# Three-layer attention block with a recurrent cell and a mixture of experts

A Trainium2 kernel in raw Bass, and a series of changes to it. Each change is traced through the code, then its result is given.

The kernel runs three layers one after another over B items: two masked cross-attention layers (the first with a gated recurrent cell) and a self-attention layer with eight experts. Each layer is a software pipeline in which a step handles item `m` for the softmax, `n = m + 1` for projections, `l = m - 1` for output, `r = m - 2` for the recurrence and `p = m + 2` for normalisation. PE writes the PSUM banks of `work`, `dense` and `score`; Activation and DVE read them, Pool does masks, powers and many loads, and SP does stores and further loads. Every engine runs its own instruction stream, and semaphores order them, among them the `Signal`s with per-item counts. Precise products use a high and a low part of each operand, such as `khl[:, 0]` written by Activation's `high` and `khl[:, 1]` written by DVE's `low`.

## The inputs

The reference program's inputs, by name, type and shape:

~~~text
x: float32 [32, 256, 256]
ctx_1024: float32 [32, 120, 256]
fside_BxSxS2_0: float32 [32, 256, 120]
mask_Bx1xSxS2_ik1: int32 [32, 1, 256, 120]
mask_BxSxS2_ik1: int32 [32, 256, 120]
g_xattn: float32 [2]
g_ffn: float32 [2]
L0_xattn_wq: float32 [256, 256]
L0_xattn_wk: float32 [256, 256]
L0_xattn_wv: float32 [256, 256]
L0_xattn_wo: float32 [256, 256]
L0_xattn_bq: float32 [256]
L0_xattn_bk: float32 [256]
L0_xattn_bv: float32 [256]
L0_xattn_bo: float32 [256]
L0_ffn_wf: float32 [256, 256]
L0_ffn_uf: float32 [256, 256]
L0_ffn_bf: float32 [256]
L0_ffn_wi: float32 [256, 256]
L0_ffn_ui: float32 [256, 256]
L0_ffn_bi: float32 [256]
L0_ffn_wc: float32 [256, 256]
L0_ffn_uc: float32 [256, 256]
L0_ffn_bc: float32 [256]
L0_ffn_wo: float32 [256, 256]
L0_ffn_uo: float32 [256, 256]
L0_ffn_bo: float32 [256]
L0_ffn_in_c: float32 [256]
L1_xattn_wq_k: float32 [256, 256]
L1_xattn_wq_b: float32 [256]
L1_xattn_wk_k: float32 [256, 256]
L1_xattn_wk_b: float32 [256]
L1_xattn_wv_k: float32 [256, 256]
L1_xattn_wv_b: float32 [256]
L1_xattn_wo_k: float32 [256, 256]
L1_xattn_wo_b: float32 [256]
L1_ffn_W_qkv: float32 [256, 768]
L1_ffn_b_qkv: float32 [768]
L1_ffn_W_gate: float32 [256, 8]
L1_ffn_b_gate: float32 [8]
L1_ffn_W_experts: float32 [8, 256, 256]
L1_ffn_b_experts: float32 [8, 256]
~~~

## The kernel

This version passes the check below. Parts that the changes do not touch are left out, as marked.

~~~python
from contextlib import ExitStack
import numpy as np
import concourse.bass as bass
from concourse import mybir
F32 = mybir.dt.float32
F32R = mybir.dt.float32r
BF16 = mybir.dt.bfloat16
I32 = mybir.dt.int32
ALU = mybir.AluOpType
ACT = mybir.ActivationFunctionType
AX = mybir.AxisListType
P = 128
D = 256
KT = D // P
S = 256
QT = S // P
S2 = 120
H = 16
HD = D // H
PAIRS = H // 2
VW = 32
E = 8
SCALE = HD ** -0.5
CLIP = 100.0 / SCALE
MASKED = 998244352.0 / SCALE
EPS = 1e-5
LINKS = 160
# ... lines 28 to 33 left out
    def at(self, L, n, k=None):
        if isinstance(n, int) and n < 0:
            return self.start[L]
        return self.start[L] + n * self.per[L] + (self.per[L] if k is None else k)
# ... lines 38 to 40 left out
    def step(self, base):
        self.base, self.k = base, 0
# ... lines 43 to 46 left out
    def at(self, k=None):
        return self.base * LINKS + (self.k if k is None else k)
# ... lines 49 to 51 left out
def flamingo_block(nc, io, out, B):
    ctx = ExitStack()
    with ctx:
        def sb(name, shape, dt=F32):
            return ctx.enter_context(nc.sbuf_tensor(name, shape, dt))
        def sem(name):
            return ctx.enter_context(nc.semaphore(name))
        def signal(name, *per):
            return Signal(sem(name), per, B)
        x1_d = nc.dram_tensor("x1_d", [B, S, D], F32, kind="Internal").ap()
        hx_d = nc.dram_tensor("hx_d", [B, S, D], F32, kind="Internal").ap()
        x2_d = nc.dram_tensor("x2_d", [B, S, D], F32, kind="Internal").ap()
        x3_d = nc.dram_tensor("x3_d", [B, S, D], F32, kind="Internal").ap()
        q_d = [nc.dram_tensor(f"q_d{L}", [B, 2, D, S], F32, kind="Internal").ap() for L in range(3)]
        k_d = [nc.dram_tensor(f"k_d{L}", [B, 2, D, S2 if L < 2 else S], F32, kind="Internal").ap() for L in range(3)]
# ... lines 67 to 87 left out
        NEXP = KT * E * D
        NSPLIT = max(len(split_w) * KT * D, NEXP + 3 * KT * D + KT * E)
# ... lines 90 to 119 left out
        STACK = 3 * HD * 2
        SHIFTED = STACK + 4
# ... lines 122 to 132 left out
        NPR = 4
# ... lines 134 to 162 left out
        def bank(name, n=1):
            return ctx.enter_context(nc.psum_tensor(name, [P, n, 512], F32))
# ... lines 165 to 168 left out
        NU = [PAIRS, PAIRS, 2 * PAIRS]
# ... lines 170 to 259 left out
        KQ = [S2, S2, P]
        KN = [S2, S2, S]
        def tokens(ap):
            return ap.rearrange("(t p) d -> p t d", p=P)
        FIRST = [4, 2, 2]
        STEPS = B + 4
        def steps(eng, L, body):
            def step(t, slot):
                def within(b):
                    return b if not isinstance(b, int) or 0 <= b < B else None
                body(slot, within(t), within(t + 1), within(t - 1), within(t - 2) if L == 0 else None, within(t + 2),
                     t + L * STEPS + 2)
# ... lines 272 to 292 left out
        NREADY = 6
        stage = [probs[:].rearrange("p a b -> p (a b)"), by_layer[:, 0:4].rearrange("p a b -> p (a b)")]
        NW = KT * D
# ... lines 296 to 310 left out
        loaded = [sum(16 * len(r[0]) for _, r in numbered[i % 2:i + 1:2]) for i in range(len(numbered))]
        def load_rounds(eng, L, only=None):
            for i, (of, (loads, _)) in enumerate(numbered):
                if of != L:
                    continue
                if i >= 2:
                    eng.wait_ge(stage_used, i - 1)
                for at, n, src in loads:
                    dst = stage[i % 2][:, at:at + n]
                    if len(src.shape) == 3:
                        dst = dst.rearrange("p (k o) -> p k o", k=src.shape[1])
                    eng.dma_start(dst, src).then_inc(stage_in[i % 2], 16)
# ... lines 323 to 353 left out
            def body(L, slot, m, n, l, r, p):
                if n is not None:
                    for part, ready in ((0, qh_ready), (1, ql_ready)):
                        store_parts(L, n, part, qhl, ready, q_d[L], S)
                if L == 2 and m is not None:
                    move_shifts(2, slot, m)
                if n is not None:
                    for part, ready in ((0, kh_ready), (1, kl_ready)):
                        store_parts(L, n, part, khl, ready, k_d[L], KN[L])
                    load_stacks(L, 1 - slot, n)
                if L == 1 and p is not None:
                    sp.wait_ge(x2_ready.sem, x2_ready.at(1, p))
                    sp.dma_start(tokens(x2_d[p]), x2[:]).then_inc(x2_stored.sem, 16)
                if l is not None:
                    store_y(L, l)
                if r is not None:
                    sp.wait_ge(hx_ready.sem, hx_ready.at(0, r))
                    sp.dma_start(tokens(hx_d[r]), hx[:]).then_inc(hx_stored.sem, 16)
# ... lines 372 to 381 left out
        def _(pool):
# ... lines 383 to 399 left out
            def load_mask(L, n):
# ... lines 401 to 403 left out
                pool.dma_start(mask_i[:], io[f"mask{L}"][n].rearrange("(t p) k -> p t k", p=P))\
                    .then_inc(mask_loaded.sem, 16)
                pool.dma_start(mask_ti[0:S2, :], io[f"mask{L}_t"][n]).then_inc(mask_loaded.sem, 16)
            def recur(r):
                done = recur_done
# ... lines 409 to 452 left out
            def body(L, slot, m, n, l, r, p, ahead):
                if L == 2 and m is not None:
                    first_experts(slot, m)
                if L == 1 and p is not None:
                    before_tanh(p)
                if L < 2 and n is not None:
                    pool.wait_ge(mask_loaded.sem, mask_loaded.at(L, n))
                    pool.sem_inc(passed, 1)
                    pool.wait_ge(tops_made.sem, tops_made.at(L, n - 1))
                    pool.sem_inc(passed, 1)
                    pool.tensor_scalar(mask_q[:], mask_i[:], MASKED, -MASKED, ALU.mult, ALU.add)\
                        .then_inc(mask_q_ready.sem, 1)
                if L < 2 and p is not None:
                    load_ctx(L, p)
                if L == 1 and p is not None:
                    after_tanh(p)
                if p is not None:
                    pool.wait_ge(var_ready.sem, var_ready.at(L, p))
                    pool.tensor_tensor(rstd[:], var_eps[:], neg_half[:], ALU.pow).then_inc(rstd_ready.sem, 1)
                if ahead is not None:
                    load_x(L, ahead)
                if L == 0 and l is not None:
                    pool.wait_ge(var1_ready.sem, var1_ready.at(0, l))
                    pool.tensor_tensor(rstd1[:], var_eps1[:], neg_half[:], ALU.pow).then_inc(rstd1_ready.sem, 1)
                if m is not None:
                    pool.wait_ge(y_ready.sem, y_ready.at(L, m - 1))
                    pool.sem_inc(passed, 1)
                    if L == 1:
                        pool.wait_ge(x2_stored.sem, x2_stored.at(1, m))
                        pool.sem_inc(passed, 1)
                    pool.dma_start(x_res[:], tokens([io["x"], x2_d, x3_d][L][m])).then_inc(res_loaded.sem, 16)
                if L == 2 and m is not None:
                    last_experts(slot, m)
                if L == 0 and r is not None:
                    recur(r)
                if L < 2 and n is not None:
                    pool.wait_ge(scores_made.sem, scores_made.at(L, n - 1))
                    pool.sem_inc(passed, 1)
                    pool.tensor_scalar(mask_k[0:S2, :], mask_ti[0:S2, :], MASKED, -MASKED, ALU.mult, ALU.add)\
                        .then_inc(mask_k_ready.sem, 1)
                if L == 1 and n is not None:
                    pool.wait_ge(probs_g_ready.sem, probs_g_ready.at(1, n - 1))
                    pool.sem_inc(passed, 1)
                    pool.dma_start(prob_k[0:S2, :], io["prob_t"][n]).then_inc(prob_loaded.sem, 16)
                if L < 2 and p is not None:
                    load_mask(L, p)
            def step(L, slot, m, n, l, r, p):
                ahead = None if p is None or (isinstance(p, int) and p == B - 1) else p + 1
                body(L, slot, m, n, l, r, p, ahead)
            load_rounds(pool, 0)
            for L in range(3):
                if L == 2:
                    load_rounds(pool, 2)
                load_x(L, 0)
                for t in range(-2, FIRST[L]):
                    step(L, t % 2, *[b if 0 <= b < B else None for b in (t, t + 1, t - 1, t - 2, t + 2)])
                with pool.Fori(FIRST[L], B - 5, 2) as t:
                    step(L, 0, t, t + 1, t - 1, t - 2, t + 2)
                    step(L, 1, t + 1, t + 2, t, t - 1, t + 3)
                for t in range(B - 4, B + 2):
                    step(L, t % 2, *[b if 0 <= b < B else None for b in (t, t + 1, t - 1, t - 2, t + 2)])
                if L < 2:
                    layer_end(pool, L)
        @block.scalar
        def _(act):
# ... lines 518 to 522 left out
            for k in range(KT):
                act.activation(cell[:, k, :], zeros[:], ACT.Identity, bias=col["in_c"][:, k:k + 1])\
                    .then_inc(gates_ready, 1)
            def high(L, n, made, ready, part, bk, b, N):
                act.wait_ge(made.sem, made.at(L, n))
                act.wait_ge(parts_stored.sem, parts_stored.at(L, n - 1))
                for k in range(KT):
                    act.activation(part[:, 0, k, 0:N], work[:, bk, k * S:k * S + N], ACT.Identity,
                                   bias=col[f"{b}{L}"][:, k:k + 1]).then_inc(ready.sem, 1)
            def gate(r, g):
                dst, b, s, bk = ((gf, "bf", 0.5, 1), (gi, "bi", 0.5, 0), (gc, "bc", 1.0, 1))[g]
                act.wait_ge(gate_made.sem, gate_made.at(0, r, g + 1))
                if g == 0:
                    act.wait_ge(cell_ready.sem, cell_ready.at(0, r - 1))
                for k in range(KT):
                    ins = act.activation(dst[:, k, :], dense[:, bk, k * S:(k + 1) * S], ACT.Tanh,
                                         bias=col[b][:, k:k + 1], scale=s)
                ins.then_inc(gate_ready.sem, 1)
# ... lines 541 to 556 left out
            def shifts_turned(L, m):
                act.wait_ge(shift_t_made.sem, shift_t_made.at(L, m))
                if L == 2:
                    act.wait_ge(shift_moved.sem, shift_moved.at(L, m - 1))
                act.activation(shift_t[0:2 * H, :], work[0:2 * H, 1, 0:S], ACT.Copy).then_inc(shift_t_ready.sem, 1)
            def turned_back(L, l):
                act.wait_ge(att_n_made.sem, att_n_made.at(L, l))
                act.activation(att_n[:], work[:, 1, :], ACT.Copy).then_inc(att_n_ready.sem, 1)
            def cross_body(L, slot, m, n, l, r, p):
                if n is not None:
                    act.wait_ge(xt_made.sem, xt_made.at(L, n))
                    act.activation(xt[:], work[:, 0, :], ACT.Copy).then_inc(xt_ready.sem, 1)
                if n is not None:
                    high(L, n, q_made, qh_ready, qhl, 1, "bq", S)
                if r is not None:
                    act.wait_ge(xt1_made.sem, xt1_made.at(0, r))
                    act.activation(xt1[:, 0], dense[:, 0, :], ACT.Copy).then_inc(xt1_ready.sem, 1)
                if n is not None:
                    high(L, n, k_made, kh_ready, khl, 0, "bk", S2)
                if m is not None:
                    shifts_turned(L, m)
                for u in range(8):
                    if m is not None:
                        exponential(L, m, u)
                    if u == 0 and L == 1 and p is not None:
                        act.wait_ge(pre_h.sem, pre_h.at(1, p))
                        act.activation(hx_in[:], hx_in[:], ACT.Tanh).then_inc(tanh_h.sem, 1)
                    if u in (1, 3, 5) and r is not None:
# ... lines 585 to 589 left out
                if m is not None:
                    attended_turned(L, m)
            def expert(slot, m, pair, t):
                act.wait_ge(exp_made.sem, exp_made.at(2, m, 2 * pair + t + 1))
                if pair == 0:
                    act.wait_ge(comb_ready.sem, comb_ready.at(2, m))
                    act.wait_ge(y_ready.sem, y_ready.at(2, m - 2))
                elif pair == 1:
                    act.wait_ge(exp_summed.sem, exp_summed.at(2, m - 1))
                else:
                    act.wait_ge(exp_summed.sem, exp_summed.at(2, m, 2))
                for a in range(2):
                    e = 2 * pair + a
                    dst = acc[slot][a][:, t, :] if pair == 0 else scaled[t if pair == 1 else pair % 2][:, a, :]
                    ins = act.activation(dst, dense[:, t, a * D:(a + 1) * D], ACT.Copy,
                                         scale=comb[:, slot, t, e:e + 1])
                ins.then_inc(exp_scaled.sem, 1)
            def experts_body(L, slot, m, n, l, r, p):
                if n is not None:
                    act.wait_ge(xt_made.sem, xt_made.at(2, n))
                    act.wait_ge(exp_made.sem, exp_made.at(2, n - 2))
                    act.activation(turned_parts[:, 1 - slot, 0], work[:, 0, :], ACT.Copy).then_inc(xt_ready.sem, 1)
                if m is not None:
                    expert(slot, m, 0, 0)
                    expert(slot, m, 0, 1)
                if n is not None:
                    high(2, n, q_made, qh_ready, qhl, 1, "bq", S)
                if m is not None:
                    expert(slot, m, 1, 0)
                if n is not None:
                    high(2, n, k_made, kh_ready, khl, 0, "bk", S)
                if m is not None:
                    expert(slot, m, 1, 1)
                    shifts_turned(2, m)
                for u in range(16):
                    if m is not None:
                        exponential(2, m, u)
                        if u in (3, 11):
                            expert(slot, m, 2 + u // 11, 1)
                    if n is not None and u == 2:
                        act.wait_ge(logits_ready.sem, logits_ready.at(2, n))
                        for t in range(QT):
                            act.activation(ge[:, t, :], lg[:, t, :], ACT.Exp, bias=nmx[:, t:t + 1],
                                           accum_out=gsum[:, t:t + 1]).then_inc(gexp_ready.sem, 1)
                    if n is not None and u == 14:
                        act.wait_ge(comb_t_made.sem, comb_t_made.at(2, n))
                        act.activation(comb_t[:], work[0:E, 1, 0:S], ACT.Copy).then_inc(comb_t_ready.sem, 1)
                if m is not None:
                    attended_turned(2, m)
                if n is not None:
                    act.wait_ge(ebias_made.sem, ebias_made.at(2, n))
                    act.wait_ge(exp_read.sem, exp_read.at(2, n - 1))
                    act.wait_ge(exp_summed.sem, exp_summed.at(2, n - 1))
                    act.activation(ebias, work[:, 1, :], ACT.Copy).then_inc(ebias_ready.sem, 1)
            def body(L, slot, m, n, l, r, p):
                (cross_body if L < 2 else experts_body)(L, slot, m, n, l, r, p)
# ... lines 646 to 650 left out
        def _(dve):
# ... lines 652 to 665 left out
            dve.tensor_copy(nmx[:], zeros[:, 0:QT]).then_inc(const_ready, 1)
            def split_rounds(L):
                for i, (of, (_, (high, low, n))) in enumerate(numbered):
                    if of != L:
# ... lines 670 to 694 left out
            def normal(dst, src, mean_var, scale):
# ... lines 696 to 698 left out
                return ins
            def low(L, n, made, high, ready, part, bk, b, N):
                dve.wait_ge(high.sem, high.at(L, n))
                for k in range(KT):
                    dve.scalar_tensor_tensor(part[:, 1, k, 0:N], work[:, bk, k * S:k * S + N],
                                             col[f"{b}{L}"][:, k:k + 1], part[:, 0, k, 0:N].bitcast(F32),
                                             ALU.add, ALU.subtract).then_inc(ready.sem, 1)
            def queries_low(L, n):
                low(L, n, q_made, qh_ready, ql_ready, qhl, 1, "bq", S)
            def keys_low(L, n):
                low(L, n, k_made, kh_ready, kl_ready, khl, 0, "bk", KN[L])
            def values(L, slot, n):
                dve.wait_ge(v_made.sem, v_made.at(L, n))
                dve.wait_ge(pv_made.sem, pv_made.at(L, n - 2))
                for t in range(1 if L < 2 else 2):
                    ins = dve.tensor_tensor(
                        vx[0:KQ[L], slot, t, :, 0:HD],
                        work[0:KQ[L], 0, t * D:(t + 1) * D].rearrange("p (h d) -> p h d", h=H),
                        row[f"bv{L}"][0:KQ[L], :].rearrange("p (h d) -> p h d", h=H), ALU.add)
                ins.then_inc(v_ready.sem, 1)
            def maximum(L, m, u):
# ... lines 720 to 722 left out
                dve.tensor_reduce(top[:, t, heads * j:heads * (j + 1)],
                                  score[:, u % 2, 0:heads * keys].rearrange("p (h k) -> p h k", h=heads),
                                  AX.X, ALU.max).then_inc(tops_read.sem, 1)
            def shift(L, m):
                dve.wait_ge(tops_read.sem, tops_read.at(L, m))
                if L == 0:
                    link(dve.tensor_scalar(top2[:], top[:], -1.0, CLIP, ALU.mult, ALU.min))
# ... lines 730 to 739 left out
            def clip(m, u):
                dve.wait_ge(raw_made.sem, raw_made.at(0, m, u + 1))
                dve.tensor_scalar(score[0:S2, u % 2, :], score[0:S2, u % 2, :], CLIP, -CLIP,
                                  ALU.min, ALU.max).then_inc(clipped.sem, 1)
            def group(m, u):
# ... lines 745 to 749 left out
                dve.tensor_tensor(probs_g[0:S2, u % NPR, :].rearrange("p (a q) -> p a q", a=2),
                                  probs[0:S2, u % NPR, :].rearrange("p (a q) -> p a q", a=2),
                                  prob_k[0:S2, :].unsqueeze(1).to_broadcast([S2, 2, S]),
                                  ALU.mult).then_inc(probs_g_ready.sem, 1)
            def attended(L, l):
                for t in range(QT):
                    dve.wait_ge(att_made.sem, att_made.at(L, l, t + 1))
                    rows = dense[:, t, :].rearrange("p (h c) -> p h c", h=H)
                    link(dve.reciprocal(rec[:, t, :], rows[:, :, HD]))
                    dve.wait_ge(dve_chain, chain.at())
                    dve.tensor_tensor(att[:, t, :].rearrange("p (h d) -> p h d", h=H), rows[:, :, 0:HD],
                                      rec[:, t, :].unsqueeze(2).to_broadcast([P, H, HD]), ALU.mult)\
                        .then_inc(att_ready.sem, 1)
            def add_bias(L, l):
                dve.wait_ge(y_made.sem, y_made.at(L, l))
                dve.tensor_tensor(y2[:], work[:, 1, :].rearrange("p (t d) -> p t d", t=QT),
                                  row[f"bo{L}"][:].unsqueeze(1).to_broadcast([P, QT, D]), ALU.add)\
                    .then_inc(y_read.sem, 1)
# ... lines 768 to 785 left out
                normal(xn, x2 if L == 1 else x_in, mv, rstd).then_inc(xn_ready.sem, 1)
            def cross_body(L, slot, m, n, l, r, p):
                for u in range(8):
                    if m is not None:
                        maximum(L, m, u)
                    if u == 1 and r is not None:
                        dve.wait_ge(rstd1_ready.sem, rstd1_ready.at(0, r))
                        dve.wait_ge(xt1_made.sem, xt1_made.at(0, r - 1))
                        normal(xn1, y, mv1, rstd1).then_inc(xn1_ready.sem, 1)
                    if u == 3 and l is not None:
                        attended(L, l)
                    if u == 5 and n is not None:
                        queries_low(L, n)
                if m is not None:
                    shift(L, m)
                if r is not None:
                    dve.wait_ge(xt1_ready.sem, xt1_ready.at(0, r))
                    dve.tensor_tensor(xt1[:, 1], dense[:, 0, :].rearrange("p (k t) -> p k t", k=KT),
                                      xt1[:, 0].bitcast(F32), ALU.subtract).then_inc(xt1_low.sem, 1)
                if n is not None:
                    keys_low(L, n)
                if n is not None:
                    values(L, 1 - slot, n)
                for u in range(8):
                    if m is not None:
                        if L == 0:
                            clip(m, u)
                        else:
                            group(m, u)
                    if u == 4 - L and p is not None:
                        stats_of(L, p)
                    if u == 6 and l is not None:
                        add_bias(L, l)
                    if u == 7 and p is not None:
                        normalised(L, p)
                if l is not None:
                    add_rows(L, l)
            def expert(slot, m, pair):
                dve.wait_ge(exp_made.sem, exp_made.at(2, m, 2 * pair + 1))
                dve.wait_ge(exp_summed.sem, exp_summed.at(2, m, 2))
                if pair == 3:
                    dve.wait_ge(exp_read.sem, exp_read.at(2, m, 1))
                for a in range(2):
                    e = 2 * pair + a
                    dst = acc[slot][a][:, 0, :]
                    ins = dve.scalar_tensor_tensor(dst, dense[:, 0, a * D:(a + 1) * D], comb[:, slot, 0, e:e + 1],
                                                   dst, ALU.mult, ALU.add)
                ins.then_inc(exp_read.sem, 1)
# ... lines 834 to 869 left out
            def experts_body(L, slot, m, n, l, r, p):
                other = 1 - slot
                for u in range(16):
                    if m is not None:
                        maximum(2, m, u)
                    if u == 3 and n is not None:
                        dve.wait_ge(xt_ready.sem, xt_ready.at(2, n))
                        dve.tensor_tensor(turned_parts[:, other, 1], work[:, 0, :].rearrange("p (k t) -> p k t", k=KT),
                                          turned_parts[:, other, 0].bitcast(F32), ALU.subtract).then_inc(xt_low.sem, 1)
                    if n is not None and u == 9:
# ... lines 880 to 882 left out
                if n is not None:
                    keys_low(2, n)
                if l is not None:
                    attended(2, l)
                if n is not None:
                    values(2, other, n)
                if n is not None:
                    logits(n)
                if m is not None:
                    expert(slot, m, 2)
                if l is not None:
                    layer_output(other, l)
                if n is not None:
                    combine(other, n)
                if p is not None:
                    stats_of(2, p)
                    normalised(2, p)
                if m is not None:
                    expert(slot, m, 3)
            def body(L, slot, m, n, l, r, p, number):
                chain.step(number)
                (cross_body if L < 2 else experts_body)(L, slot, m, n, l, r, p)
                chain.close()
            for L in range(3):
                if L == 2:
                    split_rounds(2)
                steps(dve, L, lambda slot, m, n, l, r, p, number: body(L, slot, m, n, l, r, p, number))
                if L == 0:
                    dve.memset(k_stack[STACK:STACK + 2, :, :, 0, :].bitcast(F32), 1.0).then_inc(shift_rows_set, 1)
                    dve.memset(k_stack[STACK:SHIFTED, :, :, 1, :].bitcast(F32), 1.0).then_inc(shift_rows_set, 1)
                    dve.wait_ge(shift_rows_set, 2)
                    dve.memset(k_stack[STACK:STACK + 2, :, :, 1, :].bitcast(F32), 0.0).then_inc(shift_rows_set, 1)
                    dve.wait_ge(later_in, 16 * len(later))
                    dve.wait_ge(cell_final, 1)
                    dve.tensor_tensor(cu[:], work[:, 0, :].rearrange("p (t d) -> p t d", t=QT),
                                      row["bo_f"][:].unsqueeze(1).to_broadcast([P, QT, D]), ALU.add)\
                        .then_inc(cu_ready, 1)
# ... lines 920 to 927 left out
        def _(pe):
            pe.wait_ge(first_in, 16 * len(first))
            pe.wait_ge(const_ready, NREADY)
            def mm(dst, lhs, rhs, start=True, stop=True):
                return pe.matmul(dst, lhs, rhs, start=start, stop=stop, skip_group_check=True)
            def mm3(dst, lhs, rhs, start, stop):
                mm(dst, lhs[0], rhs[0], start=start, stop=False)
                mm(dst, lhs[0], rhs[1], start=False, stop=False)
                return mm(dst, lhs[1], rhs[0], start=False, stop=stop)
            def turn(dst, src):
                for t in range(QT):
# ... lines 939 to 948 left out
            def features3(dst, o, weights, rhs):
# ... lines 950 to 954 left out
                return ins
            def rows(dst, lhs, weight, tiles=QT, M=P):
                for t in range(tiles):
                    for k in range(KT):
# ... lines 959 to 966 left out
            def turn_rows(L, n):
                pe.wait_ge(xn_ready.sem, xn_ready.at(L, n))
                pe.wait_ge(v_ready.sem, v_ready.at(L, n - 1))
                turn(work[:, 0, :], xn).then_inc(xt_made.sem, 1)
            def queries(L, n):
                pe.wait_ge(ql_ready.sem, ql_ready.at(L, n - 1))
                pe.wait_ge(xt_ready.sem, xt_ready.at(L, n))
                pe.wait_ge(y_read.sem, y_read.at(L, n - 3))
                features(work[:, 1, :], w[f"wq{L}"], xt, S).then_inc(q_made.sem, 1)
            def keys(L, n):
                pe.wait_ge(xt_ready.sem, xt_ready.at(L, n))
                pe.wait_ge(ctx_loaded.sem, ctx_loaded.at(L, n))
                features(work[:, 0, :], w[f"wk{L}"], ctx_t, S2).then_inc(k_made.sem, 1)
            def queries_half(n, xp, o):
                if o == 0:
# ... lines 982 to 987 left out
            def keys_half(n, xp, o):
# ... lines 989 to 991 left out
                if o == KT - 1:
                    ins.then_inc(k_made.sem, 1)
            def vals(L, n, xp=None):
                pe.wait_ge(kl_ready.sem, kl_ready.at(L, n))
                if L < 2:
                    ins = rows(work[:, 0, :], ctx_t, w[f"wv{L}"], tiles=1, M=S2)
                else:
                    for t in range(QT):
                        ins = rows3(work[:, 0, :], t, xp, ws["wv2"])
                ins.then_inc(v_made.sem, 1)
            def tops(L, slot, m, u):
# ... lines 1003 to 1008 left out
                else:
                    pe.wait_ge(tops_read.sem, tops_read.at(L, m, u - 1))
                if L < 2:
                    t, jj = divmod(u, 4)
# ... lines 1013 to 1035 left out
            def unit(L, u):
                return (u, 0) if L < 2 else (2 * (u // 4) + u % 2, u // 2 % 2)
            def stacked(L, slot, u):
                kq = KQ[L]
                j, kt = unit(L, u)
                depth = SHIFTED if L == 2 else STACK
                for par in range(2):
                    ins = mm(score[0:kq, u % 2, par * S:(par + 1) * S],
                             k_stack[0:depth, slot, j, par, kt * P:kt * P + kq], q_stack[0:depth, slot, j, :],
                             start=par == 0, stop=L == 2)
                return ins
# ... lines 1047 to 1055 left out
            def products(L, slot, m, u):
# ... lines 1057 to 1070 left out
                for h, dst, part, at in heads:
                    p = probs_g if L == 1 else probs
                    ins = mm(dst, vx[0:kq, slot, kt, h, :], p[0:kq, at, part], start=kt == 0, stop=L == 0 or kt == 1)
                if L == 1:
                    for h, dst, part, at in heads:
                        ins = mm(dst, ones_col[0:kq, :], probs[0:kq, at, part], start=False, stop=True)
                ins.then_inc(pv_made.sem, 2)
            def probabilities(L, slot, m, between):
                if m is None:
                    for u in range(NU[L] + 1):
                        between(u)
                    return
                if L < 2:
                    pe.wait_ge(shift_t_ready.sem, shift_t_ready.at(L, m))
                else:
                    pe.wait_ge(shift_moved.sem, shift_moved.at(2, m))
                pe.wait_ge(tops_read.sem, tops_read.at(L, m))
                if L < 2:
                    pe.wait_ge(mask_k_ready.sem, mask_k_ready.at(L, m))
                pe.wait_ge(att_t_ready.sem, att_t_ready.at(L, m - 1))
                if L == 0:
                    stacked(0, slot, 0).then_inc(raw_made.sem, 1)
                    stacked(0, slot, 1).then_inc(raw_made.sem, 1)
                for u in range(NU[L]):
                    if L == 0:
                        pe.wait_ge(clipped.sem, clipped.at(0, m, u + 1))
                        masked(u)
                        shifted(u).then_inc(scores_made.sem, 1)
                        if 1 <= u < NU[0] - 1:
                            pe.wait_ge(probs_ready.sem, probs_ready.at(0, m, u))
                            stacked(0, slot, u + 1).then_inc(raw_made.sem, 1)
                    else:
                        if u >= 2:
                            pe.wait_ge(probs_ready.sem, probs_ready.at(L, m, u - 1))
                        ins = stacked(L, slot, u)
                        if L == 1:
                            masked(u)
                            ins = shifted(u)
                        ins.then_inc(scores_made.sem, 1)
                    between(u)
                    if u % 2 == 1 and u > 1:
                        products(L, slot, m, u - 3)
                between(NU[L])
                products(L, slot, m, NU[L] - 2)
            def turn_attended(L, l, m=None):
                pe.wait_ge(att_t_ready.sem, att_t_ready.at(L, l))
                pe.wait_ge(att_ready.sem, att_ready.at(L, l - 1))
                if L == 0:
                    pe.wait_ge(hx_ready.sem, hx_ready.at(0, l - 2))
                if L == 2:
                    if m is not None:
                        pe.wait_ge(exp_scaled.sem, exp_scaled.at(2, m, 4))
                    else:
                        pe.wait_ge(exp_read.sem, exp_read.at(2, l))
                        pe.wait_ge(exp_scaled.sem, exp_scaled.at(2, l))
                for t in range(QT):
                    for g in range(4):
                        ins = pe.transpose(dense[:, t, g * P:(g + 1) * P], att_t[:, g, t * P:(t + 1) * P], ident[:])
                    ins.then_inc(att_made.sem, 1)
            def turn_back(L, l, m, n):
                pe.wait_ge(att_ready.sem, att_ready.at(L, l))
                pe.wait_ge(y_read.sem, y_read.at(L, l - 1))
                if n is not None:
                    pe.wait_ge(ql_ready.sem, ql_ready.at(L, n))
                if m is not None:
                    pe.wait_ge(shift_t_ready.sem, shift_t_ready.at(L, m))
                turn(work[:, 1, :], att).then_inc(att_n_made.sem, 1)
            def att_project_half(L, l, t):
                if t == 0:
                    pe.wait_ge(att_n_ready.sem, att_n_ready.at(L, l))
                for k in range(KT):
                    ins = mm(work[:, 1, t * D:(t + 1) * D], att_n[:, k, t * P:(t + 1) * P], w[f"wo{L}"][:, k, :],
                             start=k == 0, stop=k == KT - 1)
                if t == QT - 1:
                    ins.then_inc(y_made.sem, 1)
            def turn_recurrent(r, l):
                pe.wait_ge(xn1_ready.sem, xn1_ready.at(0, r))
                pe.wait_ge(hx_ready.sem, hx_ready.at(0, r - 1))
                if l is not None:
                    pe.wait_ge(att_ready.sem, att_ready.at(0, l))
                turn(dense[:, 0, :], xn1).then_inc(xt1_made.sem, 1)
            def gate_half(r, l, g, o):
                bk, wn, un = ((1, "wf", "uf"), (0, "wi", "ui"), (1, "wc", "uc"))[g]
                if o == 0:
                    if g == 0:
                        if l is not None:
                            pe.wait_ge(att_ready.sem, att_ready.at(0, l))
                        pe.wait_ge(cell_ready.sem, cell_ready.at(0, r - 1))
                    if g < 2:
                        pe.wait_ge(xt1_low.sem, xt1_low.at(0, r))
                    else:
                        pe.wait_ge(gate_ready.sem, gate_ready.at(0, r, 1))
                ins = features3(dense[:, bk, :], o, [ws[wn], ws[un]], [xt1, cell_parts])
                if o == KT - 1:
                    ins.then_inc(gate_made.sem, 1)
            def hidden_half(r, t):
                if t == 0:
                    pe.wait_ge(gate_ready.sem, gate_ready.at(0, r, 2))
                ins = rows3(dense[:, 0, :], t, xt1, ws["wo_f"])
                if t == QT - 1:
                    ins.then_inc(hx_made.sem, 1)
            def cross_body(L, slot, m, n, l, r, p):
                for u in range(8):
                    if m is not None:
                        tops(L, slot, m, u)
                    if u == 1 and n is not None:
                        turn_rows(L, n)
                    if u == 3 and l is not None:
                        turn_attended(L, l)
                    if u == 4 and n is not None:
                        queries(L, n)
                    if u == 6 and r is not None:
                        turn_recurrent(r, l)
                if n is not None:
                    keys(L, n)
                if m is not None:
                    shifts(L, m, n)
                if r is not None:
                    gate_half(r, l, 0, 0)
                if n is not None:
                    vals(L, n)
                def between(u):
                    if r is not None and u < 5:
                        gate_half(r, l, (u + 1) // 2, (u + 1) % 2)
                    if r is not None and u in (6, 8):
                        hidden_half(r, u // 2 - 3)
                    if l is not None and u == 1:
                        turn_back(L, l, m, n)
                    if l is not None and u in (3, 5):
                        att_project_half(L, l, u // 2 - 1)
                probabilities(L, slot, m, between)
            def expert(slot, m, l, u, halves=(0, 1)):
                pair, t = divmod(u, 2)
                xp = turned_parts[:, slot]
                for k in halves:
                    if k == 0:
                        if pair == 0 and t == 0:
                            pe.wait_ge(exp_read.sem, exp_read.at(2, m - 1))
                        elif pair == 0:
                            pe.wait_ge(exp_scaled.sem, exp_scaled.at(2, m - 1))
                        elif pair == 3 and t == 0:
                            pe.wait_ge(exp_read.sem, exp_read.at(2, m, 1))
                        elif pair == 3:
                            pe.wait_ge(exp_scaled.sem, exp_scaled.at(2, m, 5))
                        else:
                            pe.wait_ge(exp_scaled.sem, exp_scaled.at(2, m, u - 1))
                        if pair == 2 and l is not None:
                            pe.wait_ge(att_ready.sem, att_ready.at(2, l, t + 1))
                    ins = mm3(dense[:, t, :], [xp[:, part, k, t * P:(t + 1) * P] for part in range(2)],
                              [w_exp[:, part, k, 2 * pair:2 * pair + 2, :].rearrange("p e d -> p (e d)")
                               for part in range(2)], start=k == 0, stop=k == KT - 1)
                    if k == KT - 1:
                        ins.then_inc(exp_made.sem, 1)
            def experts_body(L, slot, m, n, l, r, p):
                xp = turned_parts[:, 1 - slot]
                for u in range(16):
# ... lines 1227 to 1230 left out
                    if m is not None and u in (2, 3, 4, 5):
                        expert(slot, m, l, u // 2 - 1, halves=(u % 2,))
                    if n is not None and u in (6, 7):
                        queries_half(n, xp, u % 2)
                    if m is not None and u in (8, 9):
                        expert(slot, m, l, 2, halves=(u % 2,))
                    if n is not None and u in (11, 12):
                        keys_half(n, xp, u - 11)
                if m is not None:
                    expert(slot, m, l, 3)
                    shifts(2, m, n)
                if l is not None:
                    turn_attended(2, l, m)
                if n is not None:
                    vals(2, n, xp)
                if n is not None:
                    if m is not None:
                        pe.wait_ge(shift_t_ready.sem, shift_t_ready.at(2, m))
                    pe.wait_ge(ql_ready.sem, ql_ready.at(2, n))
                    for t in range(QT):
                        ins = rows3(work[:, 1, :], t, xp, ws["w_gate"], N=E)
                    ins.then_inc(logits_made.sem, 1)
                if m is not None:
                    expert(slot, m, l, 4)
                def between(u):
                    halves = (0, 2, 4, 6, 8, 10)
                    if m is not None and u in halves:
                        expert(slot, m, l, 5 + halves.index(u) // 2, halves=(halves.index(u) % 2,))
                    if n is not None and u == 12:
                        pe.wait_ge(comb_ready.sem, comb_ready.at(2, n))
                        for t in range(QT):
                            ins = pe.transpose(work[0:E, 1, t * P:(t + 1) * P], comb[:, 1 - slot, t, :], ident[:])
                        ins.then_inc(comb_t_made.sem, 1)
                    if n is not None and u == 16:
                        pe.wait_ge(comb_t_ready.sem, comb_t_ready.at(2, n))
                        for t in range(QT):
                            ins = mm(work[:, 1, t * D:(t + 1) * D], comb_t[:, t * P:(t + 1) * P], b_exp[:])
                        ins.then_inc(ebias_made.sem, 1)
                probabilities(2, slot, m, between)
            def body(L, slot, m, n, l, r, p):
                (cross_body if L < 2 else experts_body)(L, slot, m, n, l, r, p)
            for L in range(3):
                if L == 0:
                    pe.wait_ge(stage_used, len(rounds[0]))
                    pe.wait_ge(halved, 4)
                if L == 2:
                    pe.wait_ge(stage_used, len(numbered))
                steps(pe, L, lambda slot, m, n, l, r, p, number: body(L, slot, m, n, l, r, p))
                if L == 0:
                    pe.wait_ge(later_in, 16 * len(later))
                    pe.wait_ge(cell_ready.sem, cell_ready.at(0, B - 1))
                    pe.wait_ge(v_ready.sem, v_ready.at(0, B - 1))
                    rows(work[:, 0, :], cell, w["uo_f"]).then_inc(cell_final, 1)
                if L < 2:
                    layer_end(pe, L)
def _layout(i):
# ... lines 1287 to 1308 left out
    z["sel"][0:2 * H] = np.repeat(np.tile(np.eye(H, dtype=np.float32), (2, 1)), P, axis=1)
# ... lines 1310 to 1313 left out
def kernel(**inputs):
# ... lines 1315 to 1319 left out
    io = {n: nc.dram_tensor("in_" + n, a.shape, mybir.dt.from_np(a.dtype), kind="ExternalInput").ap()
          for n, a in arrays.items()}
    out = nc.dram_tensor("out_x", arrays["x"].shape, F32, kind="ExternalOutput").ap()
# ... lines 1323 to 1326 left out
~~~

## The check

Each version is built for the chip and then run in the instruction-level simulator with its race detector on. The run must end, and the outputs must be finite and agree with the reference within bounds. A version can fail by a data race (a PSUM bank conflict among them), a semaphore race, a deadlock, NaN or inf, wrong values, a read of memory that it has not written, or a refusal by the build. The simulator fills memory that was never written with NaN and refuses most reads of bytes that still belong to an earlier tile.

## Change 1, to the kernel above

~~~diff
--- before.py
+++ after.py
@@ -631,7 +631,7 @@
                         for t in range(QT):
                             act.activation(ge[:, t, :], lg[:, t, :], ACT.Exp, bias=nmx[:, t:t + 1],
                                            accum_out=gsum[:, t:t + 1]).then_inc(gexp_ready.sem, 1)
-                    if n is not None and u == 14:
+                    if n is not None and u == 15:
                         act.wait_ge(comb_t_made.sem, comb_t_made.at(2, n))
                         act.activation(comb_t[:], work[0:E, 1, 0:S], ACT.Copy).then_inc(comb_t_ready.sem, 1)
                 if m is not None:
@@ -798,6 +798,8 @@
                         queries_low(L, n)
                 if m is not None:
                     shift(L, m)
+                if n is not None:
+                    keys_low(L, n)
                 if r is not None:
                     dve.wait_ge(xt1_ready.sem, xt1_ready.at(0, r))
                     dve.tensor_tensor(xt1[:, 1], dense[:, 0, :].rearrange("p (k t) -> p k t", k=KT),
~~~

The change moves Activation's `comb_t` copy from `u == 14` to `u == 15` and adds a `keys_low` call after `shift` in the Vector engine's `cross_body`, with the existing call kept. Two things are to be checked: whether `comb_t_ready` can rise before the tensor engine's wait in `between(16)` blocks anything Activation needs, and whether `kl_ready` rises per item by exactly the count `vals` and the stores assume.

PE transposes `comb` in `between(12)`, which raises `comb_t_made`, and waits for `comb_t_ready` in `between(16)`, after `stacked` 15 has raised its `scores_made`. Activation's `exponential` 15 runs on that, and the copy at `u == 15` follows with `comb_t_made` already up. Within this step PE's wait holds back only `products` 14 and the `ebias` matmuls, which Activation needs after the loop. This place holds.

One `low` call issues `KT` = 2 operations, each adding 1 to `kl_ready`. Two `keys_low` calls make 4 per item where the kernel above made 2, so `vals` is let through after the first call and can overwrite `work[:, 0]` under the second.

The first break is nearer. For `n` = 0, `m` and `r` are None, so the calls are adjacent on DVE. Both write `khl[:, 1, 0, 0:120]`, and only the already met `kh_ready` wait stands between. The Trainium skill's page "VectorE: DVE Perf Modes" calls the drain a start-to-start gap, not a data-visibility fence. DVE does not await the first call's `kl_ready` before the second call, so the two writes of `khl` race.

Verdict: it fails with a data race.

Result: the version failed with a data race.

~~~text
RaceCondition: Single-core race (core 0)
WRITE(khl) without proper synchronization with prior op WRITE(khl) which is DVE instruction #28, but this WRITE is only synchronized with DVE instructions through #25.
Prior Instruction I-3743 : DVE TensorScalarPtr wait:S[kh_ready]>=2 out=[dt.float32r@khl_set+512:[[1024, 128], [1, 120]]] in=[dt.float32@work_set:[[1024, 128], [1, 120]], dt.float32@col_bk0_set:[[2, 128], [1, 1]], dt.float32@khl_set:[[1024, 128], [1, 120]]] op0=AluOpType.add reverse0=False op1=AluOpType.subtract reverse1=False apply_transpose=False is_tensor_scalar_addr=False is_scalar_tensor_tensor=True is_tensor_tensor_scan=False negate_second_output=False  update:S[kl_ready]++1
[cut]
~~~

## Change 2, to the kernel above

~~~diff
--- before.py
+++ after.py
@@ -1135,14 +1135,9 @@
                 if m is not None:
                     pe.wait_ge(shift_t_ready.sem, shift_t_ready.at(L, m))
                 turn(work[:, 1, :], att).then_inc(att_n_made.sem, 1)
-            def att_project_half(L, l, t):
-                if t == 0:
-                    pe.wait_ge(att_n_ready.sem, att_n_ready.at(L, l))
-                for k in range(KT):
-                    ins = mm(work[:, 1, t * D:(t + 1) * D], att_n[:, k, t * P:(t + 1) * P], w[f"wo{L}"][:, k, :],
-                             start=k == 0, stop=k == KT - 1)
-                if t == QT - 1:
-                    ins.then_inc(y_made.sem, 1)
+            def att_project(L, l):
+                pe.wait_ge(att_n_ready.sem, att_n_ready.at(L, l))
+                rows(work[:, 1, :], att_n, w[f"wo{L}"]).then_inc(y_made.sem, 1)
             def turn_recurrent(r, l):
                 pe.wait_ge(xn1_ready.sem, xn1_ready.at(0, r))
                 pe.wait_ge(hx_ready.sem, hx_ready.at(0, r - 1))
@@ -1179,10 +1174,10 @@
                         turn_attended(L, l)
                     if u == 4 and n is not None:
                         queries(L, n)
+                    if u == 5 and n is not None:
+                        keys(L, n)
                     if u == 6 and r is not None:
                         turn_recurrent(r, l)
-                if n is not None:
-                    keys(L, n)
                 if m is not None:
                     shifts(L, m, n)
                 if r is not None:
@@ -1192,12 +1187,12 @@
                 def between(u):
                     if r is not None and u < 5:
                         gate_half(r, l, (u + 1) // 2, (u + 1) % 2)
-                    if r is not None and u in (6, 8):
-                        hidden_half(r, u // 2 - 3)
+                    if r is not None and 5 <= u < 7:
+                        hidden_half(r, u - 5)
                     if l is not None and u == 1:
                         turn_back(L, l, m, n)
-                    if l is not None and u in (3, 5):
-                        att_project_half(L, l, u // 2 - 1)
+                    if l is not None and u == 3:
+                        att_project(L, l)
                 probabilities(L, slot, m, between)
             def expert(slot, m, l, u, halves=(0, 1)):
                 pair, t = divmod(u, 2)
~~~

The change merges the attention projection's halves into one `att_project` at `u == 3`, issues `keys` at `u == 5` of the `tops` loop, and runs `hidden_half` at `u` 5 and 6. Two things are to be checked: whether `work[:, 0]` is free and `ctx_t` loaded when the earlier `keys` runs, and whether `hidden_half` writes `dense[:, 0]` only after `gate` has read it.

`turn_rows` at `u` 1 waits for `v_ready.at(L, n - 1)` and fills `work[:, 0]`; Activation copies it to `xt` and raises `xt_ready`. `keys` at `u` 5 waits for `xt_ready.at(L, n)`, which `queries` at `u` 4 already awaited, so the bank has been read. It also waits for `ctx_loaded.at(L, n)`. Pool calls `load_ctx(L, p)` ahead of the `rstd` operation for the same item. The `xn_ready` awaited at `u` 1 rests on that `rstd`, so the load is already issued and `keys` waits only for it to land. The place holds.

`between` runs gate 2's halves at `u` 3 and 4, then `hidden_half` at 5 and 6. Its first half waits for `gate_ready.at(0, r, 2)`. `gate` adds 1 per gate, and gate 1 is the one that reads `dense` bank 0; gate 2 uses bank 1. Bank 0 is therefore read before `rows3` writes it.

`att_project` keeps the wait for `att_n_ready` at `u` 3, so Activation has read `work[:, 1]` before both halves overwrite it, and `y_made` still rises once.

Verdict: it passes the check.

Result: the version passed the check.

## Change 3, to the kernel above

~~~diff
--- before.py
+++ after.py
@@ -568,11 +568,10 @@
                     act.activation(xt[:], work[:, 0, :], ACT.Copy).then_inc(xt_ready.sem, 1)
                 if n is not None:
                     high(L, n, q_made, qh_ready, qhl, 1, "bq", S)
+                    high(L, n, k_made, kh_ready, khl, 0, "bk", S2)
                 if r is not None:
                     act.wait_ge(xt1_made.sem, xt1_made.at(0, r))
                     act.activation(xt1[:, 0], dense[:, 0, :], ACT.Copy).then_inc(xt1_ready.sem, 1)
-                if n is not None:
-                    high(L, n, k_made, kh_ready, khl, 0, "bk", S2)
                 if m is not None:
                     shifts_turned(L, m)
                 for u in range(8):
@@ -792,29 +791,33 @@
                         dve.wait_ge(rstd1_ready.sem, rstd1_ready.at(0, r))
                         dve.wait_ge(xt1_made.sem, xt1_made.at(0, r - 1))
                         normal(xn1, y, mv1, rstd1).then_inc(xn1_ready.sem, 1)
-                    if u == 3 and l is not None:
-                        attended(L, l)
+                    if L == 0 and u == 3 and l is not None:
+                        attended(0, l)
                     if u == 5 and n is not None:
                         queries_low(L, n)
                 if m is not None:
                     shift(L, m)
+                if n is not None:
+                    keys_low(L, n)
                 if r is not None:
                     dve.wait_ge(xt1_ready.sem, xt1_ready.at(0, r))
                     dve.tensor_tensor(xt1[:, 1], dense[:, 0, :].rearrange("p (k t) -> p k t", k=KT),
                                       xt1[:, 0].bitcast(F32), ALU.subtract).then_inc(xt1_low.sem, 1)
-                if n is not None:
-                    keys_low(L, n)
-                if n is not None:
-                    values(L, 1 - slot, n)
+                if L == 1 and l is not None:
+                    attended(1, l)
+                if L == 1 and n is not None:
+                    values(1, 1 - slot, n)
                 for u in range(8):
                     if m is not None:
                         if L == 0:
                             clip(m, u)
                         else:
                             group(m, u)
+                    if u == 1 and L == 0 and n is not None:
+                        values(0, 1 - slot, n)
                     if u == 4 - L and p is not None:
                         stats_of(L, p)
-                    if u == 6 and l is not None:
+                    if u == 6 + L and l is not None:
                         add_bias(L, l)
                     if u == 7 and p is not None:
                         normalised(L, p)
@@ -1088,9 +1091,6 @@
                 if L < 2:
                     pe.wait_ge(mask_k_ready.sem, mask_k_ready.at(L, m))
                 pe.wait_ge(att_t_ready.sem, att_t_ready.at(L, m - 1))
-                if L == 0:
-                    stacked(0, slot, 0).then_inc(raw_made.sem, 1)
-                    stacked(0, slot, 1).then_inc(raw_made.sem, 1)
                 for u in range(NU[L]):
                     if L == 0:
                         pe.wait_ge(clipped.sem, clipped.at(0, m, u + 1))
@@ -1175,20 +1175,26 @@
                         tops(L, slot, m, u)
                     if u == 1 and n is not None:
                         turn_rows(L, n)
-                    if u == 3 and l is not None:
-                        turn_attended(L, l)
+                    if L == 0 and u == 3 and l is not None:
+                        turn_attended(0, l)
                     if u == 4 and n is not None:
                         queries(L, n)
-                    if u == 6 and r is not None:
-                        turn_recurrent(r, l)
                 if n is not None:
                     keys(L, n)
+                if r is not None:
+                    turn_recurrent(r, l)
+                if L == 1 and l is not None:
+                    turn_attended(1, l)
                 if m is not None:
                     shifts(L, m, n)
+                if L == 0 and m is not None:
+                    pe.wait_ge(tops_read.sem, tops_read.at(0, m))
+                    stacked(0, slot, 0).then_inc(raw_made.sem, 1)
+                    stacked(0, slot, 1).then_inc(raw_made.sem, 1)
+                if n is not None:
+                    vals(L, n)
                 if r is not None:
                     gate_half(r, l, 0, 0)
-                if n is not None:
-                    vals(L, n)
                 def between(u):
                     if r is not None and u < 5:
                         gate_half(r, l, (u + 1) // 2, (u + 1) % 2)
~~~

The change reorders the cross layers: `high` and `keys_low` for the keys, `turn_recurrent`, layer 1's `attended`, layer 0's `values`, and the first two `stacked` calls move. Two things are to be checked: whether the earlier `stacked` calls write `score` only after `maximum` has read it, and whether the engines' new orders leave no cycle among `raw_made`, `v_made`, `kl_ready` and `xt1_low`.

DVE's `maximum` adds 1 to `tops_read` after each of eight reads of `score[:, u % 2, ...]`. PE now waits for `tops_read.at(0, m)`, the whole item's count, before `stacked` 0 and 1 write the two `score` banks. All eight reads are finished by then, and `stacked` touches only the two stacks and `score`, not the mask, the shift or `att_t` that the waits left in `probabilities` name. `vals` and `gate_half` follow into `work` and `dense`; the Trainium skill's page "PSUM — Partial Sum Buffer" limits what a `first_mm` matmul clears to its own bank, so the accumulation begun in `score` stays intact.

In layer 0 PE issues `keys`, `turn_recurrent` and both `stacked` calls before it awaits `kl_ready` in `vals` and `xt1_low` in `gate_half`. Activation takes `high` for keys and then the `xt1` copy; DVE takes `keys_low`, then the `xt1` subtraction: the same order. `clip` 0 and 1 need `raw_made` 1 and 2, already issued. `values` then needs `v_made`, whose `vals` needs only the finished `keys_low`. `clip` 2 needs `raw_made` 3, for which PE awaits `clipped` 2, raised before `values`. In layer 1 `turn_attended` precedes `vals` as `attended` precedes `values`. No cycle forms.

Verdict: it passes the check.

Result: the version passed the check.

## Change 4, on top of change 3

~~~diff
--- before.py
+++ after.py
@@ -1259,20 +1259,19 @@
                 if m is not None:
                     expert(slot, m, l, 4)
                 def between(u):
-                    halves = (0, 2, 4, 6, 8, 10)
-                    if m is not None and u in halves:
-                        expert(slot, m, l, 5 + halves.index(u) // 2, halves=(halves.index(u) % 2,))
-                    if n is not None and u == 12:
+                    if m is not None and 2 <= u < 14 and u % 2 == 0:
+                        expert(slot, m, l, 5 + (u - 2) // 4, halves=((u - 2) // 2 % 2,))
+                    if n is not None and u == 14:
                         pe.wait_ge(comb_ready.sem, comb_ready.at(2, n))
                         for t in range(QT):
                             ins = pe.transpose(work[0:E, 1, t * P:(t + 1) * P], comb[:, 1 - slot, t, :], ident[:])
                         ins.then_inc(comb_t_made.sem, 1)
-                    if n is not None and u == 16:
-                        pe.wait_ge(comb_t_ready.sem, comb_t_ready.at(2, n))
-                        for t in range(QT):
-                            ins = mm(work[:, 1, t * D:(t + 1) * D], comb_t[:, t * P:(t + 1) * P], b_exp[:])
-                        ins.then_inc(ebias_made.sem, 1)
                 probabilities(2, slot, m, between)
+                if n is not None:
+                    pe.wait_ge(comb_t_ready.sem, comb_t_ready.at(2, n))
+                    for t in range(QT):
+                        ins = mm(work[:, 1, t * D:(t + 1) * D], comb_t[:, t * P:(t + 1) * P], b_exp[:])
+                    ins.then_inc(ebias_made.sem, 1)
             def body(L, slot, m, n, l, r, p):
                 (cross_body if L < 2 else experts_body)(L, slot, m, n, l, r, p)
             for L in range(3):
~~~

In layer 2 the change shifts the expert halves inside `between` to `u` 2 through 12, the `comb` transpose to `u == 14`, and the `ebias` matmuls to after `probabilities`. Two things are to be checked: whether `comb_t_made` can rise while Activation waits for it at `u == 14`, and whether `exp_made` reaches the counts Activation's `expert` awaits at `u` 3 and 11 without needing later `probs_ready` counts.

Activation waits for `comb_t_made` at `u == 14` after issuing `exponential` 0 to 14. PE raises it in `between(14)`, which it reaches after `probs_ready` 13 and `stacked` 14. It also needs `comb_ready`; DVE's `expert(slot, m, 2)` ahead of `combine` asks for `exp_made` 5, made before `probabilities`. The transpose therefore needs nothing behind Activation's wait. The later `ebias` matmuls await `comb_t_ready`, raised by that copy, so the copy has read `work[0:E, 1, 0:S]` before they overwrite the bank, and Activation asks for `ebias_made` only after its loop.

Unit 5 has its halves at `u` 2 and 4, unit 6 at 6 and 8, unit 7 at 10 and 12. Thus `exp_made` is 6 in `between(4)` and 8 in `between(12)`. Activation's `expert` at `u` 3 awaits 6 with four exponentials issued, and at `u` 11 awaits 8 with twelve issued. PE needs `probs_ready` 3 at `u` 4 and 11 at `u` 12. Unit 7's `exp_scaled` 5 comes from Activation's call at `u` 3. Each count can be raised without anything that stands behind its waiter.

Verdict: it passes the check.

Result: the version passed the check.

## Change 5, on top of change 3

~~~diff
--- before.py
+++ after.py
@@ -499,11 +499,10 @@
             def step(L, slot, m, n, l, r, p):
                 ahead = None if p is None or (isinstance(p, int) and p == B - 1) else p + 1
                 body(L, slot, m, n, l, r, p, ahead)
-            load_rounds(pool, 0)
             for L in range(3):
-                if L == 2:
-                    load_rounds(pool, 2)
                 load_x(L, 0)
+                if L != 1:
+                    load_rounds(pool, L)
                 for t in range(-2, FIRST[L]):
                     step(L, t % 2, *[b if 0 <= b < B else None for b in (t, t + 1, t - 1, t - 2, t + 2)])
                 with pool.Fori(FIRST[L], B - 5, 2) as t:
@@ -906,9 +905,9 @@
                 chain.step(number)
                 (cross_body if L < 2 else experts_body)(L, slot, m, n, l, r, p)
                 chain.close()
+                if L == 2 and isinstance(p, int) and p == 0:
+                    split_rounds(2)
             for L in range(3):
-                if L == 2:
-                    split_rounds(2)
                 steps(dve, L, lambda slot, m, n, l, r, p, number: body(L, slot, m, n, l, r, p, number))
                 if L == 0:
                     dve.memset(k_stack[STACK:STACK + 2, :, :, 0, :].bitcast(F32), 1.0).then_inc(shift_rows_set, 1)
~~~

The change makes Pool call `load_x(L, 0)` before `load_rounds`, and makes the Vector engine run `split_rounds(2)` after layer 2's first step instead of before it. Two things are to be checked: whether the `stage` buffers, `probs` and `by_layer[:, 0:4]`, stay untouched by that first step, and whether Pool's `stage_used` waits can be met before Pool produces the `rstd_ready` that step needs.

Layer 2's first step has `p` = 0 and `m`, `n`, `l` None. DVE's `experts_body` then runs only `stats_of` and `normalised`, and the `exponential` calls that fill `probs` stand under `m is not None`. `probs` is not touched by that step, and `by_layer` does not matter, since the step cannot end.

In `load_rounds`, round `i` waits for `stage_used` at `i - 1`, one count per round split. Layer 2's split weights take `NEXP + 3 * KT * D + KT * E` = 5648 columns, and `probs` as a stage has `NPR` times 512 = 2048, so with the other stage no larger they need at least three rounds. With R = `len(rounds[0])`, layer 0 leaves `stage_used` at R. Rounds R and R + 1 need R - 1 and R and go out. Round R + 2 needs R + 1.

Only DVE's `split_rounds(2)` adds that count, and it now follows the `p` = 0 body. In that body `normalised` needs `rstd`, which Pool computes in `step(L, ...)`, after `load_rounds(pool, L)`. Pool waits for DVE and DVE for Pool; PE waits for `len(numbered)` splits behind them. The kernel deadlocks.

Verdict: it deadlocks.

Result: the version deadlocked.

~~~text
DeadlockException: Deadlock detected!
simulate(): machine quiescent with 5 timeline(s) still parked — deadlock:
  Core 0: DVE waits for PL, PL waits for DVE.
  The program has branches, so an instruction said to be still to come may never run.
  Core 0: DVE is stuck at I-5322 (EventSemaphore, just before kernel.py:695): rstd_ready (Sem132) is 64 and must be >= 65. PL I-1873 (TensorTensor, kernel.py:471) would add 1, but comes 4 instructions after I-1868, where PL is stuck; 7 more instructions would add to it.
  Core 0: PL is stuck at I-1868 (DMACopy, kernel.py:322): stage_used (Sem104) is 3 and must be >= 4. DVE I-5329 (TensorTensor, kernel.py:675) would add 1, but comes 5 instructions after I-5322, where DVE is stuck; 2 more instructions would add to it.
[cut]
~~~

## Change 6, on top of change 3

~~~diff
--- before.py
+++ after.py
@@ -623,8 +623,8 @@
                 for u in range(16):
                     if m is not None:
                         exponential(2, m, u)
-                        if u in (3, 11):
-                            expert(slot, m, 2 + u // 11, 1)
+                        if u in (5, 13):
+                            expert(slot, m, 2 + u // 13, 1)
                     if n is not None and u == 2:
                         act.wait_ge(logits_ready.sem, logits_ready.at(2, n))
                         for t in range(QT):
~~~

The change moves Activation's two `expert` calls inside layer 2's exponential loop from `u` 3 and 11 to `u` 5 and 13, with the pair computed as `2 + u // 13`. Two things are to be checked: whether the tensor engine's wait for `exp_scaled.at(2, m, 5)` in `between(8)` can be met by the call at `u == 5`, and whether the pairs passed are still 2 and 3.

Each Activation `expert` call adds 1 to `exp_scaled`. Four calls precede the loop: pairs 0 and 1, both `t`. The fifth is now at `u == 5`. It waits for `exp_made.at(2, m, 6)`, and PE finishes unit 5 in `between(2)`. PE's `between(8)` starts unit 7 and waits for `exp_scaled.at(2, m, 5)`. Before it, `u` 8 waits for `probs_ready` 7, which covers `exponential` 6, and Activation issues that one behind the `u == 5` call. `exponential` 5 itself needs the scores PE makes at `u` 5, and the `products` that read its `probs` slot before are issued at `u` 3. So the fifth count needs nothing from `between(8)` or later, and unit 7 overwrites `dense[:, 1]` after unit 5 has been read there.

`2 + u // 13` is 2 for `u` = 5 and 3 for `u` = 13, with `t` = 1 in both. The second call waits for `exp_made` 8, made in `between(10)`. PE gets there with `probs_ready` 9, and Activation has issued fourteen exponentials before that wait. `comb_t_made`, awaited next at `u == 14`, comes from `between(12)`, which needs `probs_ready` 11. Pairs, counts and order all hold.

Verdict: it passes the check.

Result: the version passed the check.
